# A change to a kernel

A Trainium2 kernel in raw Bass. Each change is traced through the code before it is run; then its result is given, and at the end why.

## The kernel

This version passes the check below. Parts that the changes do not touch are left out, as marked.

~~~python
from contextlib import ExitStack
import concourse.bass as bass
from concourse import mybir
F32 = mybir.dt.float32
F32R = mybir.dt.float32r
BF16 = mybir.dt.bfloat16
I16 = mybir.dt.int16
I32 = mybir.dt.int32
U32 = mybir.dt.uint32
ALU = mybir.AluOpType
ACT = mybir.ActivationFunctionType
AX = mybir.AxisListType
P = 128
QD = 32
NQ = P // QD
QMAX = 127.0
CLIP = 1e-5
RMS_EPS = 1e-6
def adaln_ffn_moe(nc, x, cond, taps, rms_w, WkT, WoT, gamma, beta, w1T, w2T, w3T, Wr, We, be, out):
    B, S, D = x.shape
    FF = w1T.shape[1]
# ... lines 22 to 24 left out
    NT = TOK // P
    TB = S // P
    BLK = 8
    NBLK = B * BLK
    KD = D // P
    KF = FF // P
    CH = 512
    NC = FF // CH
    NI = D // NQ
# ... lines 34 to 40 left out
    UN = 4
# ... lines 42 to 46 left out
    with ctx:
        def sem(name):
            return ctx.enter_context(nc.semaphore(name))
        def dram(name, shape):
            return nc.dram_tensor(name, shape, F32, kind="Internal").ap()
        proj_d = dram("proj_scratch", (B, D))
# ... lines 53 to 58 left out
        def place(name, at, shape, dt=F32):
            n = 4 if dt in (F32, F32R) else 2
            size = n
            for s in shape[1:]:
                size *= s
            assert at >= 0 and at + size // 4 <= words, (name, at, size, words)
            return nc.alloc_sbuf_tensor_at(name, list(shape), dt, offset=base + 4 * at)
        a_x, a_w12, a_w3, a_T = 0, NT * D, NT * D + KD * FF, NT * D + KD * FF + KF * D // 2
        a_h = a_T + NI * WIN
        X = place("X", a_x, [P, NT, D])
        XP = place("XP", a_x, [P, NBLK, NI])
        W12 = place("W12", a_w12, [P, KD, 2 * FF], BF16)
        W3 = place("W3", a_w3, [P, KF, D], BF16)
        T = place("T", a_T, [P, NI, WIN])
        stage0 = place("stage0", a_T, [P, 4, FF])
        stage1 = place("stage1", a_h, [P, 4, FF])
        H = [place(f"H{i}", a_h + FF * i, [P, FF]) for i in range(2)]
# ... lines 76 to 79 left out
        Ih = place("Ih", a + FF + 2 * CH, [P, FF], I16)
        BD = [place(f"BD{i}", a_h + 2 * GI * P * i, [P, 2, GI, P]) for i in range(2)]
        a_s = a_h + 4 * FF
# ... lines 83 to 85 left out
        PJ = [place(f"PJ{i}", a_s + D * (4 + i), [P, D]) for i in range(2)]
        X1 = [place(f"X1{i}", a_s + D * (6 + i), [P, D]) for i in range(2)]
        WkS = place("WkS", a_s, [P, KD, D])
        WoS = place("WoS", a_s + KD * D, [P, KD, D])
        a = a_s + 8 * D
        Iy = place("Iy", a, [P, D], I16)
        Qy = [place(f"Qy{i}", a + D // 2 * (1 + i), [P, D], BF16) for i in range(2)]
        QyT = [place(f"QyT{i}", a + D // 2 * (3 + i), [P, KD, P], BF16) for i in range(2)]
        a += D // 2 * 5
        GAM = place("GAM", a, [P, D])
        BET = place("BET", a + D, [P, D])
        JUNK = place("JUNK", a + 2 * D, [P, FF], BF16)
        TMP = place("TMP", a + 2 * D, [P, FF], I16)
        a += 2 * D + FF // 2
        TZ = place("TZ", a, [P, KD, PADW])
# ... lines 101 to 107 stand in the diff
        QB = place("QB", a_w3 + 3 * D, [P, D])
        PROJ = place("PROJ", a_w3 + 4 * D, [P, D])
        KJ = place("KJ", a_w3 + 5 * D, [P, D])
# ... lines 111 to 114 left out
        MSK = place("MSK", a_w3 + 7 * D + 3 * P, [P, B])
        AMX = place("AMX", a_w3 + 7 * D + 3 * P + B, [P, B])
        ATT = place("ATT", a_w3 + 7 * D + 3 * P + 2 * B, [P, KD * B])
        DOT, KSS, KRS, SCO, ATC = (sm[:, 64 + i:65 + i] for i in range(5))
        GMX, GSM = sm[0:1, 70:70 + B], EROW[:, 2 * P:2 * P + B]
        def col(i):
            return [sm[:, 2 * i + t:2 * i + t + 1] for t in range(2)]
        YMS, YR, YM, YO, YI, YQ, OG, OU = (col(i) for i in range(8))
        HMS, HR, HM, HO, HI, HQ, OD, RSTD = (col(8 + i) for i in range(8))
        MV = [sm[:, 32 + 2 * t:34 + 2 * t] for t in range(2)]
# ... lines 125 to 130 stand in the diff
        def where(e):
            return (e + E // 2) % E
        WRAW = [place(f"WRAW{e}", (2 * where(e) + 1) * NEXP, [P, KD, D]) for e in range(E)]
# ... lines 134 to 138 left out
        ZH = [place(f"ZH{i}", a_h + D * (UN + i), [P, KD, P], F32R) for i in range(2)]
# ... lines 140 to 165 left out
        SA, SB = LG, L2
# ... lines 167 to 179 left out
        TE, ENDA, ENDB, STA = (place(n, a + E * (1 + i), [P, E]) for i, n in enumerate(("TE", "ENDA", "ENDB", "STA")))
# ... lines 181 to 188 left out
        PS = ctx.enter_context(nc.psum_tensor("PS", [P, 8, CH], F32))
# ... lines 190 to 194 left out
        x_in = [sem(f"x_in{i}") for i in range(8)]
        att_in, wo_in, norm_in, taps_in, taps_out = sem("att_in"), sem("wo_in"), sem("norm_in"), sem("taps_in"), sem("taps_out")
        w_in = [[sem(f"w_in{w}_{c}") for c in range(4)] for w in range(3)]
        T_in, proj_out = sem("T_in"), sem("proj_out")
        pj_in = [sem(f"pj_in{t}") for t in range(2)]
        x1_out = [sem(f"x1_out{t}") for t in range(2)]
        xp_in, z_out = sem("xp_in"), sem("z_out")
        const = sem("const")
        repr_sum, repr_ev, repr_T, repr_Tev, keys_done = sem("repr_sum"), sem("repr_ev"), sem("repr_T"), sem("repr_Tev"), sem("keys_done")
        rwq_done, kss_done, dot_done, krs_done = sem("rwq_done"), sem("kss_done"), sem("dot_done"), sem("krs_done")
        sco_done, row_done, soft_v, soft_e, colT_done = sem("sco_done"), sem("row_done"), sem("soft_v"), sem("soft_e"), sem("colT_done")
        att_v, att_pe, att_copy, proj_pe, proj_ev = sem("att_v"), sem("att_pe"), sem("att_copy"), sem("proj_pe"), sem("proj_ev")
        att_pool = sem("att_pool")
        w_abs, w_tot, w_step, w_round, w_tern = (sem(n) for n in ("w_abs", "w_tot", "w_step", "w_round", "w_tern"))
        sum_done, stats_done, mv_done, gam_done, y_done, ymax_done = (sem(n) for n in ("sum_done", "stats_done", "mv_done", "gam_done", "y_done", "ymax_done"))
        ysq_done, rstd_done, yo_done, yi_done, yq_done = (sem(n) for n in ("ysq_done", "rstd_done", "yo_done", "yi_done", "yq_done"))
        yint_done, yqt_done, tr1_done, qyt_done = (sem(n) for n in ("yint_done", "yqt_done", "tr1_done", "qyt_done"))
        pool_a = sem("pool_a")
# ... lines 213 to 218 stand in the diff
        route_in, route_v, route_e = sem("route_in"), sem("route_v"), sem("route_e")
        route_p, cnt_done, pre_done = sem("route_p"), sem("cnt_done"), sem("pre_done")
        oh_done, tab_done, slots_done = sem("oh_done"), sem("tab_done"), sem("slots_done")
        we_in = [sem(f"we_in{e}") for e in range(E // 2)]
        wh_done, wl_pool, wl_dve, be_in = sem("wh_done"), sem("wl_pool"), sem("wl_dve"), sem("be_in")
        ix_done = sem("ix_done")
        zr_in = [sem(f"zr_in{i}") for i in range(UN)]
        y_out = [sem(f"y_out{i}") for i in range(UN)]
        trz_done, zh_done, zl_done, exp_done, ys_done = (sem(n) for n in ("trz_done", "zh_done", "zl_done", "exp_done", "ys_done"))
        x1c_in, yc_in = ([sem(f"{n}{i}") for i in range(NGR // 2)] for n in ("x1c_in", "yc_in"))
        out_done = sem("out_done")
        mix_a, mix_done = sem("mix_a"), sem("mix_done")
        block = ctx.enter_context(nc.Block())
        def over_tiles(eng, slot):
            for n in range(2 * TB):
                slot(n, n % TB, n == 0, False)
            with eng.Fori(2, B - 1) as b:
                for t in range(TB):
# ... lines 237 to 242 stand in the diff
            for m in range(UN):
                slot(m, m, True, False)
            with eng.Fori(1, MT // UN - 1) as g:
                for i in range(UN):
                    slot(g * UN + i, i, False, False)
            for m in range(MT - UN, MT):
                slot(m, m % UN, False, True)
# ... lines 250 to 274 stand in the diff
                    sp.wait_ge(sum_done, n - 1)
                b = n // TB if isinstance(n, int) else (n - t) // TB
                sp.dma_start(PJ[t][:], bass.AP(proj_d.tensor, b * D, [[0, P], [1, D]])).then_inc(pj_in[t], 16)
            def store_x1(n, t):
                sp.wait_ge(x1_done, n + 1)
                sp.dma_start(x1_d[bass.ds(n * P, P), :], X1[t][:]).then_inc(x1_out[t], 16)
            def load_xp(b):
                for t in range(TB):
                    sp.wait_ge(x1_out[t], 16 * b + 16)
                for j in range(NQ):
                    src = bass.AP(x1_d.tensor, b * S * D + j * NI, [[D, QD], [QD * D, BLK], [1, NI]])
# ... lines 286 to 300 stand in the diff
                load_xp(b - 1)
                load_pj(b * TB + 3, 1)
                store_x1(b * TB, 0)
            store_x1(NT - 3, 1)
            load_xp(B - 2)
            store_x1(NT - 2, 0)
            store_x1(NT - 1, 1)
            load_xp(B - 1)
# ... lines 309 to 311 left out
            sp.wait_ge(u_done, NC * NT)
# ... lines 313 to 319 left out
            with sp.Fori(0, B) as b:
                for j in range(NQ):
                    dst = bass.AP(z_d.tensor, b * S * D + j * NI, [[D, QD], [QD * D, BLK], [1, NI]])
                    sp.dma_start(dst, XP[QD * j:QD * j + QD, bass.ds(b * BLK, BLK), :]).then_inc(z_out, 16)
            sp.dma_start(BEB[:].rearrange("p e d -> p (e d)"), bass.AP(be.tensor, 0, [[0, P], [1, E * D]])).then_inc(be_in, 16)
            sp.wait_ge(zc_done, NT)
            sp.wait_ge(z_out, 16 * NQ * B)
# ... lines 327 to 344 left out
        def _(pool):
            pool.memset(ONES[:], 1.0).then_inc(const, 1)
            pool.memset(SELW[:], 1.0).then_inc(const, 1)
            pool.memset(MHALF, -0.5).then_inc(const, 1)
            pool.memset(TZ[:], 0.0).then_inc(const, 1)
            pool.wait_ge(const, 4)
            pool.affine_select(out=IDF[:], in_=ONES[:], compare_op=ALU.is_equal, fill=0.0, base=0,
                               pattern=[[-1, P]], channel_multiplier=1).then_inc(const, 1)
            pool.affine_select(out=SELW[:], in_=SELW[:], compare_op=ALU.is_ge, fill=0.0, base=QD * (P - NQ),
                               pattern=[[-QD, 2 * P - NQ]], channel_multiplier=1).then_inc(const, 1)
            pool.affine_select(out=MSK[:], in_=ONES[:, 0:B], compare_op=ALU.is_ge, fill=0.0, base=0,
                               pattern=[[-BLK, B]], channel_multiplier=1).then_inc(const, 1)
            pool.wait_ge(const, 7)
            pool.affine_select(out=SELW[:], in_=SELW[:], compare_op=ALU.is_ge, fill=0.0, base=QD - 1 - QD * (P - NQ),
                               pattern=[[QD, 2 * P - NQ]], channel_multiplier=-1)
            pool.affine_select(out=MSK[:], in_=MSK[:], compare_op=ALU.is_ge, fill=0.0, base=BLK - 1,
                               pattern=[[BLK, B]], channel_multiplier=-1)
            pool.tensor_copy(IDB[:], IDF[:]).then_inc(const, 1)
            pool.wait_ge(kss_done, 1)
            pool.tensor_scalar(KRS, KSS, 1.0 / D, RMS_EPS, ALU.mult, ALU.add).then_inc(att_pool, 1)
            pool.wait_ge(att_pool, 1)
            pool.tensor_tensor(KRS, KRS, MHALF, ALU.pow).then_inc(krs_done, 1)
            def reg(value):
                return value if isinstance(value, int) else pool.to_reg(value)
            def rstd(n, t):
# ... lines 370 to 443 stand in the diff
            for t in range(TB):
                pool.wait_ge(x1_out[t], 16 * B)
            pool.iota(IOE[:].bitcast(I32), pattern=[[0, NT], [1, E]], base=0, channel_multiplier=0).then_inc(route_p, 1)
# ... lines 447 to 456 left out
            pool.wait_ge(z_out, 16 * NQ * B)
            def gather(m, i, n_ix):
# ... lines 459 to 462 left out
                pool.tensor_copy(IXG[i][:], IDG[:, bass.ds(m, 1)]).then_inc(ix_done, 1)
# ... lines 464 to 467 left out
            def scatter(m, i, n_ix):
# ... lines 469 to 474 left out
                pool.tensor_copy(IXS[i][:], IDS[:, bass.ds(m, 1)]).then_inc(ix_done, 1)
# ... lines 476 to 482 left out
            def slot(m, i, first, last):
                ahead = UN - 1
                if not last or m + ahead < MT:
                    gather(m + ahead, (i + ahead) % UN, 2 * m + ahead)
                    scatter(m, i, 2 * m + ahead + 1)
                else:
                    scatter(m, i, MT + m)
# ... lines 490 to 526 stand in the diff
                nc.scalar.copy(QyT[t][:].rearrange("p k m -> p (k m)"), TY[:, 0:D]).then_inc(qyt_done, 1)
            def silu(n, t, c):
# ... lines 529 to 535 stand in the diff
            def evac_tr2(n):
                for h in range(2):
                    act.wait_ge(tr2_done, 2 * n + h + 1)
# ... lines 539 to 549 stand in the diff
                if not first:
# ... lines 551 to 561 stand in the diff
                for h in range(2):
                    for m in range(GI // 4):
                        act.wait_ge(conv_done, (2 * gg + h) * (GI // 4) + m + 1)
                        bk = bank[(h * (GI // 4) + m)]
                        nc.scalar.copy(XP[:, :, bass.ds((2 * gg + h) * GI + 4 * m, 4)],
                                       bk.rearrange("p (i a) -> p a i", i=4)).then_inc(z_done, 1)
            act.wait_ge(z_done, 4 * NG)
            def z_copy(n, t):
                if not early(n):
                    act.wait_ge(zt_pe, n - 1)
                nc.scalar.copy(ZC[t][:].rearrange("p q c -> p (q c)"),
                               XP[:, bass.ds(n * NQ, NQ), :].rearrange("p q c -> p (q c)")).then_inc(zc_done, 1)
            for t in range(TB):
                act.wait_ge(x1_out[t], 16 * B)
# ... lines 576 to 582 left out
            for e in range(E):
                act.wait_ge(we_in[e % (E // 2)], 16 * (2 * e // E + 1))
                if e == 4:
                    act.wait_ge(z_out, 16 * NQ * B)
# ... lines 587 to 594 left out
            for g in range(NGR):
                act.wait_ge(mix_done, UN * (g + 1))
                dst = out.rearrange("b s d -> (b s) d")[UN * P * g:UN * P * g + UN * P, :].rearrange("(u p) d -> p u d", p=P)
                act.dma_start(dst, X1C[:, UN * g:UN * g + UN, :]).then_inc(out_done, 16)
            act.wait_ge(out_done, 16 * NGR)
        @block.vector
# ... lines 601 to 628 stand in the diff
            dve.wait_ge(kss_done, 1)
            dve.wait_ge(rwq_done, 1)
            nc.vector.tensor_tensor_reduce(QB[:], bank[5], RW[:], 1.0, 0.0, ALU.mult, ALU.add, DOT).then_inc(dot_done, 1)
# ... lines 632 to 636 left out
            nc.vector.tensor_reduce(GMX, row, AX.X, ALU.max).then_inc(soft_v, 1)
# ... lines 638 to 643 left out
            nc.vector.tensor_reduce(GSM, ee, AX.X, ALU.add).then_inc(soft_v, 1)
# ... lines 645 to 647 left out
            nc.vector.tensor_tensor(ROWS[:].rearrange("o (b k) -> o b k", k=BLK), ee,
                                    GMX.rearrange("o (b k) -> o b k", k=1).broadcast_to([1, B, BLK]),
                                    ALU.mult).then_inc(soft_v, 1)
            dve.wait_ge(colT_done, 1)
            nc.vector.tensor_copy(ATC, bank[7][:, P:P + 1]).then_inc(att_v, 1)
# ... lines 653 to 659 stand in the diff
                                        PJ[t][:], ALU.add).then_inc(sum_done, 1)
                dve.wait_ge(sum_done, n + 1)
                nc.vector.bn_stats(BS[t], SUM[t][:]).then_inc(stats_done, 1)
            def front_2(n, t):
                dve.wait_ge(norm_in, 32)
                dve.wait_ge(stats_done, n + 1)
                nc.vector.bn_aggr(MV[t], BS[t]).then_inc(mv_done, 1)
                dve.wait_ge(mv_done, n + 1)
                nc.vector.scalar_tensor_tensor(out=SUM[t][:], in0=SUM[t][:], scalar=MV[t][:, 0:1], in1=GAM[:],
                                               op0=ALU.subtract, op1=ALU.mult).then_inc(gam_done, 1)
            def front_3(n, t):
                dve.wait_ge(gam_done, n + 1)
                dve.wait_ge(rstd_done, n + 1)
                if not early(n):
                    dve.wait_ge(ysq_done, n - 1)
                nc.vector.scalar_tensor_tensor(out=Y[t][:], in0=SUM[t][:], scalar=RSTD[t], in1=BET[:],
                                               op0=ALU.mult, op1=ALU.add).then_inc(y_done, 1)
                dve.wait_ge(y_done, n + 1)
                nc.vector.tensor_reduce(YM[t], Y[t][:], AX.X, ALU.max, apply_absolute_value=True).then_inc(ymax_done, 1)
            def front_4(n, t):
                dve.wait_ge(yo_done, n + 1)
                nc.vector.reciprocal(YI[t], YO[t]).then_inc(yi_done, 1)
            def front_5(n, t):
                dve.wait_ge(yq_done, n + 1)
                nc.vector.tensor_scalar(Iy[:], Y[t][:], YQ[t], QMAX, ALU.mult, ALU.min).then_inc(yint_done, 1)
                dve.wait_ge(yint_done, n + 1)
                if not early(n):
                    dve.wait_ge(tr1_done, n - 1)
                nc.vector.tensor_copy(Qy[t][:], Iy[:]).then_inc(yqt_done, 1)
            def h_mul(n, t, c):
                p = NC * n + c
# ... lines 691 to 701 stand in the diff
                dve.wait_ge(hq_done, n + 1)
                nc.vector.tensor_scalar(Ih[:], H[t][:], HQ[t], QMAX, ALU.mult, ALU.min).then_inc(hint_done, 1)
                dve.wait_ge(hint_done, n + 1)
                if not (isinstance(n, int) and n == 0):
                    dve.wait_ge(tr2_done, 2 * n)
                nc.vector.tensor_copy(Qh[:], Ih[:]).then_inc(qh_done, 1)
            def x1_add(n, t):
# ... lines 709 to 743 stand in the diff
            nc.vector.memset(BD[0][:], 0.0).then_inc(bd_zero, 1)
            dve.wait_ge(bd_zero, 2)
            dve.wait_ge(T_in, 16 * NQ)
            def spread(g, h, first):
                if not first:
# ... lines 749 to 759 left out
            for t in range(TB):
                dve.wait_ge(x1_out[t], 16 * B)
# ... lines 762 to 796 left out
            nc.vector.tensor_tensor(CNT[:], OH1[:], OH2[:], ALU.add).then_inc(cnt_done, 1)
# ... lines 798 to 809 left out
            src, dst, d = SA, SB, 1
            while d < NT:
                nc.vector.tensor_copy(dst[:, 0:d, :], src[:, 0:d, :])
                v(nc.vector.tensor_tensor(dst[:, d:NT, :], src[:, d:NT, :], src[:, 0:NT - d, :], ALU.add))
                src, dst, d = dst, src, 2 * d
# ... lines 815 to 818 left out
            src, dst, d = ENDA, ENDB, 1
            while d < E:
                nc.vector.tensor_copy(dst[:, 0:d], src[:, 0:d])
                v(nc.vector.tensor_tensor(dst[:, d:E], src[:, d:E], src[:, 0:E - d], ALU.add))
                src, dst, d = dst, src, 2 * d
# ... lines 824 to 865 left out
            nc.vector.tensor_scalar(IDG[:], TTOK[:], -float(P), 0.0, ALU.add, ALU.max).then_inc(slots_done, 1)
# ... lines 867 to 877 left out
            def slot(m, i, first, last):
# ... lines 879 to 882 left out
                if not first:
                    dve.wait_ge(y_out[i], 16 * (m // UN) if isinstance(m, int) else 4 * (m - i))
                nc.vector.tensor_tensor(YS[i][:], bank[i], BEB[:, bass.ds(e, 1), :].rearrange("p o d -> p (o d)"),
                                        ALU.add).then_inc(ys_done, 1)
            over_slots(dve, slot)
            for g in range(NGR):
# ... lines 889 to 892 left out
                for u in range(UN):
                    n = UN * g + u
                    nc.vector.scalar_tensor_tensor(out=X1C[:, n, :], in0=yc[0][:, u, :], scalar=P1[:, n:n + 1], in1=X1C[:, n, :],
                                                   op0=ALU.mult, op1=ALU.add).then_inc(mix_a, 1)
                for u in range(UN):
                    n = UN * g + u
                    dve.wait_ge(mix_a, n + 1)
                    nc.vector.scalar_tensor_tensor(out=X1C[:, n, :], in0=yc[1][:, u, :], scalar=P2[:, n:n + 1], in1=X1C[:, n, :],
                                                   op0=ALU.mult, op1=ALU.add).then_inc(mix_done, 1)
        @block.tensor
        def _(pe):
            pe.wait_ge(const, 8)
            for n in range(NT):
# ... lines 906 to 908 left out
                i = nc.tensor.matmul(bank[5], SELW[:, o:o + P], X[:, n, :], start=(n == 0), stop=(n == NT - 1))
            i.then_inc(repr_sum, 1)
            def weight_total(w):
                pe.wait_ge(w_abs, 4 * w + 4)
                if w:
# ... lines 914 to 920 stand in the diff
            i.then_inc(repr_T, 1)
            pe.wait_ge(repr_Tev, 1)
            pe.wait_ge(att_in, 48)
            for k in range(KD):
                i = nc.tensor.matmul(bank[5], RT[:, k, :], WkS[:, k, :], start=(k == 0), stop=(k == KD - 1))
# ... lines 926 to 931 left out
            for k in range(KD):
                i = nc.tensor.matmul(bank[7][:, 256 + B * k:256 + B * k + B], R[:, P * k:P * k + P], AMX[:],
# ... lines 934 to 936 left out
            pe.wait_ge(wo_in, 16)
            for k in range(KD):
# ... lines 939 to 946 stand in the diff
                    pe.wait_ge(qyt_done, n)
                for k in range(KD):
                    i = nc.tensor.transpose(TY[:, P * k:P * k + P], Qy[t][:, P * k:P * k + P], IDB[:])
                i.then_inc(tr1_done, 1)
            def up(n, t, c):
# ... lines 952 to 957 stand in the diff
                for k in range(KD):
                    i = nc.tensor.matmul(GP[c % 2], QyT[t][:, k, :], W12[:, k, CH * c:CH * c + CH],
                                         start=(k == 0), stop=(k == KD - 1))
                i.then_inc(g_done, 1)
                if free:
                    pe.wait_ge(hm_done, p - 1)
                for k in range(KD):
                    i = nc.tensor.matmul(UP[c % 2], QyT[t][:, k, :], W12[:, k, FF + CH * c:FF + CH * c + CH],
                                         start=(k == 0), stop=(k == KD - 1))
                i.then_inc(u_done, 1)
            def turn_h(n):
                pe.wait_ge(qh_done, n + 1)
                for h in range(2):
                    if not (isinstance(n, int) and n == 0):
                        pe.wait_ge(qt_done, 2 * n + h - 1)
                    for k in range(KF // 2):
                        kk = KF // 2 * h + k
                        i = nc.tensor.transpose(TR[h][:, P * k:P * k + P], Qh[:, P * kk:P * kk + P], IDB[:])
                    i.then_inc(tr2_done, 1)
# ... lines 977 to 1000 stand in the diff
            pe.wait_ge(xp_in, 16 * NQ * B)
            pe.wait_ge(x1_done, NT)
            def conv(g, h, first):
                pe.wait_ge(bd_done, g + 1)
                for i in range(GI):
                    m = i // 4
                    if i % 4 == 0 and not first:
# ... lines 1008 to 1059 left out
            def turn_r(m, i, early):
                t = i % 2
                pe.wait_ge(zr_in[i], 16 * (m // UN + 1) if isinstance(m, int) else 4 * (m - i) + 16)
# ... lines 1063 to 1114 left out
~~~

## The check

Each version is built for the chip and then run in the instruction-level simulator with its race detector on. The run must end, and the outputs must be finite and agree with the reference within bounds. A version can fail by a data race, a semaphore race, a deadlock, NaN or inf, wrong values, a read of memory that it has not written, or a refusal by the build. The simulator fills memory that was never written with NaN and refuses most reads of bytes that still belong to an earlier tile.

## Change 1, to the kernel above

~~~diff
--- before.py
+++ after.py
@@ -101,7 +101,7 @@
         a += KD * PADW
         IDF = place("IDF", a, [P, P])
         IDB = place("IDB", a + P, [P, P], BF16)
-        sm = place("sm", a + P + P // 2, [P, 96])
+        sm = place("sm", a + P + P // 2, [P, 112])
         R = place("R", a_w3, [P, D])
         RT = place("RT", a_w3 + D, [P, KD, P])
         RW = place("RW", a_w3 + 2 * D, [P, D])
@@ -125,6 +125,10 @@
         BS = [sm[:, 36 + 6 * t:42 + 6 * t] for t in range(2)]
         WSUM, WMEAN, WSC = ([sm[:, 48 + 3 * i + w:49 + 3 * i + w] for w in range(3)] for i in range(3))
         MHALF = sm[:, 57:58]
+        HMC = [sm[:, 96 + NC * t:96 + NC * t + NC] for t in range(2)]
+        HSA, HSB = ([sm[:, 104 + 2 * i + t:105 + 2 * i + t] for t in range(2)] for i in range(2))
+        OUF = [sm[:, 108 + t:109 + t] for t in range(2)]
+        PA, PH = 7, 6
         WPART = place("WPART", a_w3 + 7 * D + 3 * P + 2 * B + KD * B, [P, 12])
         NEXP = KD * D
         W2 = place("W2", 0, [P, E, 2, KD, D], F32R)
@@ -213,6 +217,7 @@
         g_done, u_done, silu_done, hm_done = (sem(n) for n in ("g_done", "u_done", "silu_done", "hm_done"))
         hsq_done, hmax_done, ho_done, hi_done, hq_done = (sem(n) for n in ("hsq_done", "hmax_done", "ho_done", "hi_done", "hq_done"))
         pool_h = sem("pool_h")
+        hmc_done = sem("hmc_done")
         hint_done, qh_done, tr2_done, qt_done, down_done, x1_done = (sem(n) for n in ("hint_done", "qh_done", "tr2_done", "qt_done", "down_done", "x1_done"))
         bd_zero, bd_done, conv_done, z_done = sem("bd_zero"), sem("bd_done"), sem("conv_done"), sem("z_done")
         zc_done, zt_pe, zt_done, lg_done = sem("zc_done"), sem("zt_pe"), sem("zt_done"), sem("lg_done")
@@ -237,6 +242,8 @@
                     slot(b * TB + t, t, False, False)
             for t in range(TB):
                 slot(NT - TB + t, t, False, t == TB - 1)
+        def there(n):
+            return not isinstance(n, int) or n < NT
         def early(n):
             return isinstance(n, int) and n < 2
         def over_slots(eng, slot):
@@ -250,25 +257,29 @@
         EP = 5
         @block.sync
         def _(sp):
-            sp.dma_start(RW[:], bass.AP(rms_w.tensor, 0, [[0, P], [1, D]])).then_inc(att_in, 16)
-            sp.dma_start(QB[:], bass.AP(cond.tensor, D, [[0, P], [1, D]])).then_inc(att_in, 16)
-            for i in range(8):
+            def load_x(i):
                 w = NT // 8
                 sp.dma_start(X[:, w * i:w * i + w, :], x.rearrange("b (u p) d -> p (b u) d", p=P)[:, w * i:w * i + w, :]) \
                     .then_inc(x_in[i], 16)
+            for i in range(4):
+                load_x(i)
+            sp.dma_start(RW[:], bass.AP(rms_w.tensor, 0, [[0, P], [1, D]])).then_inc(att_in, 16)
+            sp.dma_start(QB[:], bass.AP(cond.tensor, D, [[0, P], [1, D]])).then_inc(att_in, 16)
+            sp.dma_start(WkS[:], WkT.rearrange("(k p) d -> p k d", p=P)).then_inc(att_in, 16)
+            for i in range(4, 8):
+                load_x(i)
+            sp.dma_start(WoS[:], WoT.rearrange("(k p) d -> p k d", p=P)).then_inc(wo_in, 16)
+            for w, (wT, st) in enumerate(((w1T, stage0), (w2T, stage1))):
+                for c in range(KD):
+                    sp.dma_start(st[:, c, :], wT[P * c:P * c + P, :]).then_inc(w_in[w][c], 16)
             sp.dma_start(GAM[:], bass.AP(gamma.tensor, 0, [[0, P], [1, D]])).then_inc(norm_in, 16)
             sp.dma_start(BET[:], bass.AP(beta.tensor, 0, [[0, P], [1, D]])).then_inc(norm_in, 16)
             sp.wait_ge(const, 8)
             sp.dma_start(TZ[:, :, WIN - K:WIN], taps.rearrange("(k p) u -> p k u", p=P)).then_inc(taps_in, 16)
+            sp.wait_ge(proj_ev, 1)
+            sp.dma_start(proj_d, PROJ[0:B, :]).then_inc(proj_out, 16)
             sp.wait_ge(taps_in, 16)
             sp.dma_start(taps_d.rearrange("(k p) u -> p k u", p=P), TZ[:]).then_inc(taps_out, 16)
-            sp.wait_ge(w_tern, 4)
-            for c in range(4):
-                kc = KF // 4
-                sp.dma_start(stage0[:, c, :], w3T.rearrange("(k p) d -> p k d", p=P)[:, kc * c:kc * c + kc, :]) \
-                    .then_inc(w_in[2][c], 16)
-            sp.wait_ge(proj_ev, 1)
-            sp.dma_start(proj_d, PROJ[0:B, :]).then_inc(proj_out, 16)
             sp.wait_ge(proj_out, 16)
             def load_pj(n, t):
                 if not early(n):
@@ -286,15 +297,19 @@
                     sp.dma_start(XP[QD * j:QD * j + QD, bass.ds(b * BLK, BLK), :], src).then_inc(xp_in, 16)
             load_pj(0, 0)
             load_pj(1, 1)
+            for c in range(4):
+                kc = KF // 4
+                sp.wait_ge(w_tern, 2 * c + 1)
+                sp.dma_start(stage0[:, :, CH * c:CH * c + CH], w3T.rearrange("(k p) d -> p k d", p=P)[:, kc * c:kc * c + kc, :]) \
+                    .then_inc(w_in[2][c], 16)
+            load_pj(2, 0)
             sp.wait_ge(w_tern, 12)
             sp.wait_ge(taps_out, 16)
             for j in range(NQ):
                 src = bass.AP(taps_d.tensor, j * NI * PADW, [[1, QD], [PADW, NI], [1, WIN]])
                 sp.dma_start(T[QD * j:QD * j + QD, :, :], src).then_inc(T_in, 16)
-            for t in range(TB):
-                load_pj(2 + t, t)
-                if t:
-                    store_x1(0, 0)
+            load_pj(3, 1)
+            store_x1(0, 0)
             with sp.Fori(1, B - 1) as b:
                 load_pj(b * TB + 2, 0)
                 store_x1(b * TB - 1, 1)
@@ -370,74 +385,81 @@
                 nth = reg(n + 1)
                 pool.wait_ge(const, 8)
                 pool.wait_ge(mv_done, nth)
-                pool.tensor_scalar(RSTD[t], MV[t][:, 1:2], 1.0, RMS_EPS, ALU.mult, ALU.add).then_inc(pool_a, 1)
-                pool.wait_ge(pool_a, 7 * n + 1)
+                pool.tensor_scalar(RSTD[t], MV[t][:, 1:2], RMS_EPS, None, ALU.add).then_inc(pool_a, 1)
+                pool.wait_ge(pool_a, PA * n + 1)
                 pool.tensor_tensor(RSTD[t], RSTD[t], MHALF, ALU.pow).then_inc(rstd_done, 1)
             def y_scales(n, t):
                 nth = reg(n + 1)
-                step5 = reg(7 * n + 4)
-                step6 = reg(7 * n + 5)
+                step4 = reg(PA * n + 3)
+                step5 = reg(PA * n + 4)
                 pool.wait_ge(const, 8)
                 pool.wait_ge(ysq_done, nth)
                 pool.tensor_scalar(YR[t], YMS[t], 1.0 / D, RMS_EPS, ALU.mult, ALU.add).then_inc(pool_a, 1)
-                pool.wait_ge(pool_a, 7 * n + 2)
+                pool.wait_ge(pool_a, PA * n + 2)
                 pool.tensor_tensor(YR[t], YR[t], MHALF, ALU.pow).then_inc(pool_a, 1)
-                pool.wait_ge(pool_a, 7 * n + 3)
+                pool.wait_ge(const, 8)
+                pool.wait_ge(pool_a, step4)
                 pool.wait_ge(ymax_done, nth)
-                pool.tensor_tensor(YO[t], YR[t], YM[t], ALU.mult).then_inc(pool_a, 1)
+                pool.tensor_scalar(YO[t], YM[t], YR[t], CLIP, ALU.mult, ALU.max).then_inc(pool_a, 1)
                 pool.wait_ge(const, 8)
                 pool.wait_ge(pool_a, step5)
-                pool.tensor_scalar(YO[t], YO[t], CLIP, None, ALU.max).then_inc(pool_a, 1)
-                pool.wait_ge(const, 8)
-                pool.wait_ge(pool_a, step6)
                 pool.tensor_scalar(YO[t], YO[t], 1.0 / QMAX, None, ALU.mult).then_inc(yo_done, 1)
                 pool.wait_ge(yi_done, n + 1)
                 pool.tensor_tensor(YQ[t], YR[t], YI[t], ALU.mult).then_inc(yq_done, 1)
+            def y_units(n, t):
+                step7 = reg(PA * n + 6)
                 if not early(n):
                     pool.wait_ge(silu_done, NC * (n - 1))
-                    pool.wait_ge(pool_h, 7 * (n - 1))
+                    pool.wait_ge(pool_h, PH * (n - 1))
                 pool.wait_ge(yo_done, n + 1)
-                pool.wait_ge(w_step, 9)
+                pool.wait_ge(w_step, 6)
                 pool.tensor_tensor(OG[t], YO[t], WMEAN[0], ALU.mult).then_inc(pool_a, 1)
                 pool.tensor_tensor(OU[t], YO[t], WMEAN[1], ALU.mult).then_inc(pool_a, 1)
+                pool.wait_ge(const, 8)
+                pool.wait_ge(pool_a, step7)
+                pool.tensor_scalar(OUF[t], OU[t], 1.0 / FF, None, ALU.mult).then_inc(pool_a, 1)
             def h_scales(n, t):
                 nth = reg(n + 1)
-                y_steps = reg(7 * (n + 1))
-                step2 = reg(7 * n + 1)
-                step6 = reg(7 * n + 5)
-                step7 = reg(7 * n + 6)
+                squares = reg(2 * n + 2)
+                y_steps = reg(PA * (n + 1))
+                step2 = reg(PH * n + 1)
+                step5 = reg(PH * n + 4)
+                step6 = reg(PH * n + 5)
                 pool.wait_ge(const, 8)
-                pool.wait_ge(hsq_done, nth)
+                pool.wait_ge(hsq_done, squares)
                 pool.wait_ge(pool_a, y_steps)
-                pool.tensor_scalar(HR[t], HMS[t], OU[t], OU[t], ALU.mult, ALU.mult).then_inc(pool_h, 1)
+                pool.tensor_scalar(HR[t], HSA[t], HSB[t], OU[t], ALU.add, ALU.mult).then_inc(pool_h, 1)
                 pool.wait_ge(const, 8)
                 pool.wait_ge(pool_h, step2)
-                pool.tensor_scalar(HR[t], HR[t], 1.0 / FF, RMS_EPS, ALU.mult, ALU.add).then_inc(pool_h, 1)
-                pool.wait_ge(pool_h, 7 * n + 2)
+                pool.tensor_scalar(HR[t], HR[t], OUF[t], RMS_EPS, ALU.mult, ALU.add).then_inc(pool_h, 1)
+                pool.wait_ge(pool_h, PH * n + 2)
                 pool.tensor_tensor(HR[t], HR[t], MHALF, ALU.pow).then_inc(pool_h, 1)
-                pool.wait_ge(pool_h, 7 * n + 3)
+                pool.wait_ge(pool_h, PH * n + 3)
                 pool.tensor_tensor(HR[t], HR[t], OU[t], ALU.mult).then_inc(pool_h, 1)
-                pool.wait_ge(pool_h, 7 * n + 4)
-                pool.wait_ge(hmax_done, n + 1)
-                pool.tensor_tensor(HO[t], HR[t], HM[t], ALU.mult).then_inc(pool_h, 1)
+                pool.wait_ge(const, 8)
+                pool.wait_ge(pool_h, step5)
+                pool.wait_ge(hmax_done, nth)
+                pool.tensor_scalar(HO[t], HM[t], HR[t], CLIP, ALU.mult, ALU.max).then_inc(pool_h, 1)
                 pool.wait_ge(const, 8)
                 pool.wait_ge(pool_h, step6)
-                pool.tensor_scalar(HO[t], HO[t], CLIP, None, ALU.max).then_inc(pool_h, 1)
-                pool.wait_ge(const, 8)
-                pool.wait_ge(pool_h, step7)
                 pool.tensor_scalar(HO[t], HO[t], 1.0 / QMAX, None, ALU.mult).then_inc(ho_done, 1)
                 pool.wait_ge(hi_done, n + 1)
                 pool.tensor_tensor(HQ[t], HR[t], HI[t], ALU.mult).then_inc(hq_done, 1)
                 if not early(n):
                     pool.wait_ge(x1_done, n - 1)
+                pool.wait_ge(w_step, 9)
                 pool.tensor_tensor(OD[t], HO[t], WMEAN[2], ALU.mult).then_inc(pool_h, 1)
-            rstd(0, 0)
-            y_scales(0, 0)
+            for n in range(2):
+                rstd(n, n)
+                y_scales(n, n)
+                y_units(n, n)
             def slot(n, t, first, last):
-                if not last:
-                    rstd(n + 1, 1 - t)
-                    y_scales(n + 1, 1 - t)
+                if there(n + 2):
+                    rstd(n + 2, t)
+                    y_scales(n + 2, t)
                 h_scales(n, t)
+                if there(n + 2):
+                    y_units(n + 2, t)
             over_tiles(pool, slot)
             pool.wait_ge(x1_done, NT)
             pool.memset(BD[1][:], 0.0).then_inc(bd_zero, 1)
@@ -490,37 +512,37 @@
             over_slots(pool, slot)
         @block.scalar
         def _(act):
-            act.dma_start(WkS[:], WkT.rearrange("(k p) d -> p k d", p=P)).then_inc(att_in, 16)
-            for w, (wT, st) in enumerate(((w1T, stage0), (w2T, stage1))):
-                for c in range(KD):
-                    act.dma_start(st[:, c, :], wT[P * c:P * c + P, :]).then_inc(w_in[w][c], 16)
-            act.dma_start(WoS[:], WoT.rearrange("(k p) d -> p k d", p=P)).then_inc(wo_in, 16)
-            def weight_abs(w):
+            def weight_abs(w, c, out):
                 st = stage1 if w == 1 else stage0
-                for c in range(4):
-                    act.wait_ge(w_in[w][c], 16)
-                    if w or c:
-                        act.wait_ge(w_abs, 4 * w + c)
-                    nc.scalar.activation(PS[:, 0:4, :].rearrange("p a c -> p (a c)"), st[:, c, :], ACT.Abs,
-                                         accum_out=WPART[:, 4 * w + c:4 * w + c + 1]).then_inc(w_abs, 1)
-            weight_abs(0)
-            weight_abs(1)
+                act.wait_ge(w_in[w][c], 16)
+                if w or c:
+                    act.wait_ge(w_abs, 4 * w + c)
+                src = stage0[:, :, CH * c:CH * c + CH] if w == 2 else st[:, c, :]
+                nc.scalar.activation(out, src, ACT.Abs, accum_out=WPART[:, 4 * w + c:4 * w + c + 1]).then_inc(w_abs, 1)
+            UNUSED = PS[:, 0:4, :].rearrange("p a c -> p (a c)")
             act.wait_ge(repr_T, 1)
             nc.scalar.copy(RT[:].rearrange("p k m -> p (k m)"), bank[7]).then_inc(repr_Tev, 1)
+            weight_abs(0, 0, UNUSED)
             act.wait_ge(keys_done, 1)
             nc.scalar.activation(KJ[:], bank[5], ACT.Square, accum_out=KSS).then_inc(kss_done, 1)
             act.wait_ge(soft_v, 2)
             nc.scalar.activation(EROW[:, P:2 * P], EROW[:, 0:P], ACT.Exp).then_inc(soft_e, 1)
+            weight_abs(0, 1, UNUSED)
             act.wait_ge(att_pe, 1)
             nc.scalar.copy(ATT[:], bank[7][:, 256:256 + KD * B]).then_inc(att_copy, 1)
+            weight_abs(0, 2, UNUSED)
+            weight_abs(0, 3, UNUSED)
             act.wait_ge(proj_pe, 1)
             nc.scalar.copy(PROJ[0:B, :], bank[4][0:B, :]).then_inc(proj_ev, 1)
-            weight_abs(2)
+            for c in range(4):
+                weight_abs(1, c, UNUSED)
             def square_y(n, t):
                 act.wait_ge(y_done, n + 1)
                 if not early(n):
                     act.wait_ge(yq_done, n - 1)
-                    act.wait_ge(hsq_done, n - 1)
+                    act.wait_ge(hsq_done, 2 * n - 2)
+                elif n:
+                    act.wait_ge(ysq_done, 1)
                 nc.scalar.activation(JUNK[:, 0:D], Y[t][:], ACT.Square, accum_out=YMS[t]).then_inc(ysq_done, 1)
             def evac_tr1(n, t):
                 act.wait_ge(tr1_done, n + 1)
@@ -529,7 +551,7 @@
                 p = NC * n + c
                 act.wait_ge(g_done, p + 1)
                 if c == 0:
-                    act.wait_ge(pool_a, 7 * (n + 1))
+                    act.wait_ge(pool_a, PA * (n + 1))
                 if not (isinstance(n, int) and n == 0 and c < 2):
                     act.wait_ge(hm_done, p - 1)
                 nc.scalar.activation(SG[c % 2][:], GP[c % 2], ACT.Silu, scale=OG[t]).then_inc(silu_done, 1)
@@ -539,11 +561,19 @@
                     k = KF // 2
                     nc.scalar.copy(QT[:, k * h:k * h + k, :].rearrange("p k m -> p (k m)"), TR[h]).then_inc(qt_done, 1)
             def square_h(n, t):
-                act.wait_ge(hm_done, NC * (n + 1))
-                act.wait_ge(ysq_done, n + 2 if not (isinstance(n, int) and n == NT - 1) else NT)
-                nc.scalar.activation(JUNK[:], H[t][:], ACT.Square, accum_out=HMS[t]).then_inc(hsq_done, 1)
+                act.wait_ge(hm_done, NC * n + NC - 1)
+                act.wait_ge(ysq_done, n + 2 if there(n + 2) else NT)
+                if isinstance(n, int) and n == 1:
+                    act.wait_ge(w_abs, 12)
+                if not early(n):
+                    act.wait_ge(hq_done, n - 1)
+                most = FF - CH
+                nc.scalar.activation(JUNK[:, 0:most], H[t][:, 0:most], ACT.Square, accum_out=HSA[t]).then_inc(hsq_done, 1)
+                act.wait_ge(hm_done, NC * n + NC)
+                nc.scalar.activation(JUNK[:, most:FF], H[t][:, most:FF], ACT.Square, accum_out=HSB[t]).then_inc(hsq_done, 1)
             square_y(0, 0)
             evac_tr1(0, 0)
+            square_y(1, 1)
             def slot(n, t, first, last):
                 silu(n, t, 0)
                 silu(n, t, 1)
@@ -551,11 +581,16 @@
                     evac_tr2(n - 1)
                 silu(n, t, 2)
                 silu(n, t, 3)
-                if not last:
-                    square_y(n + 1, 1 - t)
+                if there(n + 1):
+                    evac_tr1(n + 1, 1 - t)
                 square_h(n, t)
-                if not last:
-                    evac_tr1(n + 1, 1 - t)
+                if there(n + 2):
+                    square_y(n + 2, t)
+                if first:
+                    act.wait_ge(ysq_done, 3)
+                    act.wait_ge(hsq_done, 2)
+                    for c in range(4):
+                        weight_abs(2, c, JUNK[:].rearrange("p (k c) -> p k c", k=4))
             over_tiles(act, slot)
             evac_tr2(NT - 1)
             with act.Fori(0, NG // 2) as gg:
@@ -601,28 +636,28 @@
         def _(dve):
             dve.wait_ge(att_in, 48)
             nc.vector.tensor_tensor(RW[:], RW[:], QB[:], ALU.mult).then_inc(rwq_done, 1)
-            def ternary(w):
+            def mean(w):
                 dve.wait_ge(w_tot, w + 1)
-                if w == 2:
-                    dve.wait_ge(ysq_done, 1)
                 nc.vector.tensor_reduce(WSUM[w], bank[6][:, 4 * w:4 * w + 4], AX.X, ALU.add).then_inc(w_step, 1)
                 dve.wait_ge(w_step, 3 * w + 1)
                 nc.vector.tensor_scalar(WMEAN[w], WSUM[w], 1.0 / WCOUNT, CLIP, ALU.mult, ALU.max).then_inc(w_step, 1)
                 dve.wait_ge(w_step, 3 * w + 2)
                 nc.vector.reciprocal(WSC[w], WMEAN[w]).then_inc(w_step, 1)
                 dve.wait_ge(w_step, 3 * w + 3)
-                st = stage1 if w == 1 else stage0
-                for c in range(4):
-                    if w == 2:
-                        dst = W3[:].rearrange("p k d -> p (k d)")[:, FF * c:FF * c + FF]
-                    else:
-                        dst = W12[:, c, FF * w:FF * w + FF]
-                    if w or c:
-                        dve.wait_ge(w_tern, 4 * w + c)
-                    nc.vector.tensor_scalar(TMP[:], st[:, c, :], WSC[w], 1.0, ALU.mult, ALU.min).then_inc(w_round, 1)
-                    dve.wait_ge(w_round, 4 * w + c + 1)
-                    nc.vector.tensor_scalar(dst, TMP[:], -1.0, None, ALU.max).then_inc(w_tern, 1)
-            ternary(0)
+            chunks = [0]
+            def ternary(w, c):
+                src = (stage1 if w == 1 else stage0)[:, :, CH * c:CH * c + CH]
+                if w == 2:
+                    dst = W3[:, KF // 4 * c:KF // 4 * (c + 1), :]
+                else:
+                    dst = W12[:, :, FF * w + CH * c:FF * w + CH * c + CH]
+                rounded = (Ih if w == 2 else TMP)[:].rearrange("p (k c) -> p k c", k=4)
+                if chunks[0]:
+                    dve.wait_ge(w_tern, chunks[0])
+                nc.vector.tensor_scalar(rounded, src, WSC[w], 1.0, ALU.mult, ALU.min).then_inc(w_round, 1)
+                chunks[0] += 1
+                dve.wait_ge(w_round, chunks[0])
+                nc.vector.tensor_scalar(dst, rounded, -1.0, None, ALU.max).then_inc(w_tern, 1)
             dve.wait_ge(repr_sum, 1)
             nc.vector.tensor_copy(R[:], bank[5]).then_inc(repr_ev, 1)
             dve.wait_ge(keys_done, 1)
@@ -653,7 +688,10 @@
             dve.wait_ge(att_v, 1)
             dve.wait_ge(const, 8)
             nc.vector.tensor_scalar(AMX[:], MSK[:], ATC, None, ALU.mult).then_inc(att_v, 1)
-            ternary(1)
+            mean(0)
+            mean(1)
+            ternary(0, 0)
+            ternary(1, 0)
             def front_1(n, t):
                 dve.wait_ge(pj_in[t], 16 * (n // 2 + 1) if isinstance(n, int) else 8 * (n - t) + 16)
                 nc.vector.tensor_tensor(SUM[t][:], X[:, n, :] if isinstance(n, int) else X[:, bass.ds(n, 1), :].rearrange("p o d -> p (o d)"),
@@ -691,11 +729,15 @@
                 dve.wait_ge(u_done, p + 1)
                 dve.wait_ge(silu_done, p + 1)
                 if not early(n) and c == 0:
-                    dve.wait_ge(hsq_done, n - 1)
+                    dve.wait_ge(hsq_done, 2 * n - 2)
                 nc.vector.tensor_tensor(H[t][:, CH * c:CH * c + CH], SG[c % 2][:], UP[c % 2], ALU.mult).then_inc(hm_done, 1)
-            def h_max(n, t):
-                dve.wait_ge(hm_done, NC * (n + 1))
-                nc.vector.tensor_reduce(HM[t], H[t][:], AX.X, ALU.max, apply_absolute_value=True).then_inc(hmax_done, 1)
+            def h_max(n, t, c):
+                dve.wait_ge(hm_done, NC * n + c + 1)
+                nc.vector.tensor_reduce(HMC[t][:, c:c + 1], H[t][:, CH * c:CH * c + CH], AX.X, ALU.max,
+                                        apply_absolute_value=True).then_inc(hmc_done, 1)
+                if c == NC - 1:
+                    dve.wait_ge(hmc_done, NC * (n + 1))
+                    nc.vector.tensor_reduce(HM[t], HMC[t], AX.X, ALU.max).then_inc(hmax_done, 1)
             def h_quant(n, t):
                 dve.wait_ge(ho_done, n + 1)
                 nc.vector.reciprocal(HI[t], HO[t]).then_inc(hi_done, 1)
@@ -709,35 +751,51 @@
                 dve.wait_ge(down_done, n + 1)
                 if not early(n):
                     dve.wait_ge(x1_out[t], 16 * ((n - t) // 2) if isinstance(n, int) else 8 * (n - t))
-                dve.wait_ge(pool_h, 7 * (n + 1))
+                dve.wait_ge(pool_h, PH * (n + 1))
                 xn = X[:, n, :] if isinstance(n, int) else X[:, bass.ds(n, 1), :].rearrange("p o d -> p (o d)")
                 nc.vector.scalar_tensor_tensor(out=X1[t][:], in0=DN, scalar=OD[t], in1=xn,
                                                op0=ALU.mult, op1=ALU.add).then_inc(x1_done, 1)
             dve.wait_ge(norm_in, 32)
             front_1(0, 0)
             front_2(0, 0)
+            ternary(0, 1)
             front_3(0, 0)
+            ternary(1, 1)
             front_4(0, 0)
             front_5(0, 0)
-            ternary(2)
+            for c in (2, 3):
+                for w in range(2):
+                    ternary(w, c)
+            front_1(1, 1)
+            front_2(1, 1)
+            front_3(1, 1)
+            front_4(1, 1)
             def slot(n, t, first, last):
+                ahead = there(n + 2)
                 h_mul(n, t, 0)
-                if not last:
-                    front_1(n + 1, 1 - t)
+                if there(n + 1):
+                    front_5(n + 1, 1 - t)
+                h_max(n, t, 0)
                 h_mul(n, t, 1)
-                if not last:
-                    front_2(n + 1, 1 - t)
+                if ahead:
+                    front_1(n + 2, t)
+                h_max(n, t, 1)
                 h_mul(n, t, 2)
-                if not last:
-                    front_3(n + 1, 1 - t)
+                if ahead:
+                    front_2(n + 2, t)
+                h_max(n, t, 2)
                 h_mul(n, t, 3)
-                if not last:
-                    front_4(n + 1, 1 - t)
-                h_max(n, t)
-                if not last:
-                    front_5(n + 1, 1 - t)
+                h_max(n, t, 3)
+                if ahead:
+                    front_3(n + 2, t)
                 h_quant(n, t)
-                if not first:
+                if ahead:
+                    front_4(n + 2, t)
+                if first:
+                    mean(2)
+                    for c in range(4):
+                        ternary(2, c)
+                else:
                     x1_add(n - 1, 1 - t)
             over_tiles(dve, slot)
             x1_add(NT - 1, 1)
@@ -914,7 +972,6 @@
                     pe.wait_ge(w_step, 3 * w - 2)
                 nc.tensor.matmul(bank[6][:, 4 * w:4 * w + 4], ONES[:], WPART[:, 4 * w:4 * w + 4],
                                  start=True, stop=True).then_inc(w_tot, 1)
-            weight_total(0)
             pe.wait_ge(repr_ev, 1)
             for k in range(KD):
                 i = nc.tensor.transpose(bank[7][:, P * k:P * k + P], R[:, P * k:P * k + P], IDF[:])
@@ -939,8 +996,8 @@
                 i = nc.tensor.matmul(bank[4][0:B, :], ATT[:, B * k:B * k + B], WoS[:, k, :],
                                      start=(k == 0), stop=(k == KD - 1))
             i.then_inc(proj_pe, 1)
+            weight_total(0)
             weight_total(1)
-            weight_total(2)
             def turn_y(n, t):
                 pe.wait_ge(yqt_done, n + 1)
                 if not (isinstance(n, int) and n == 0):
@@ -952,6 +1009,8 @@
                 p = NC * n + c
                 if c == 0:
                     pe.wait_ge(qyt_done, n + 1)
+                if isinstance(n, int) and n == 0:
+                    pe.wait_ge(w_tern, 2 * c + 2)
                 free = not (isinstance(n, int) and n == 0 and c < 2)
                 if free:
                     pe.wait_ge(silu_done, p - 1)
@@ -977,24 +1036,27 @@
             def down(n):
                 if not (isinstance(n, int) and n == 0):
                     pe.wait_ge(x1_done, n)
+                else:
+                    pe.wait_ge(w_tern, 12)
                 for k in range(KF):
                     if k % (KF // 2) == 0:
                         pe.wait_ge(qt_done, 2 * n + k // (KF // 2) + 1)
                     i = nc.tensor.matmul(DN, QT[:, k, :], W3[:, k, :], start=(k == 0), stop=(k == KF - 1))
                 i.then_inc(down_done, 1)
             turn_y(0, 0)
-            pe.wait_ge(w_tern, 12)
             def slot(n, t, first, last):
                 up(n, t, 0)
                 up(n, t, 1)
+                if isinstance(n, int) and n == 1:
+                    weight_total(2)
                 if not first:
                     turn_h(n - 1)
                 up(n, t, 2)
                 up(n, t, 3)
+                if there(n + 1):
+                    turn_y(n + 1, 1 - t)
                 if not first:
                     down(n - 1)
-                if not last:
-                    turn_y(n + 1, 1 - t)
             over_tiles(pe, slot)
             turn_h(NT - 1)
             down(NT - 1)
~~~

### Trace

**Step 1. Hunks in order.**
- `sm` grows from 96 to 112 columns. New views are `HMC` (96..103), `HSA`/`HSB` (104..107) and `OUF` (108, 109), with `PA, PH = 7, 6`.
- Semaphore `hmc_done` and helper `there(n)` are added.
- SP: the loads are reordered. w3 now arrives in `stage0[:, :, CH*c:...]` after `w_tern >= 2c+1`. `load_pj(2, 0)` comes before the `w_tern >= 12` wait.
- Pool: `y_units` is split out, h_scales has six steps, and the slot runs `rstd(n+2)`, `y_scales(n+2)`, `h_scales(n)`, `y_units(n+2)`.
- ACT: weight_abs runs per chunk, abs of w3 goes into `JUNK`, square_h is in two parts, and square_y runs two tiles ahead.
- - DVE: `mean` is split out of `ternary`, whose chunks use `TMP`, or `Ih` for w=2. They are interleaved with the front stages. `h_max` runs per chunk, and the slot order is new.
- PE: weight_total moves, up(0, c) waits on w_tern, and turn_y goes before down.

**Step 2. New columns of sm.** The old views end at column 68 for ATC and at `70 + B` for GMX. That GMX view could reach column 96 or beyond only for B above 26, and B is not printed. GMX is used in the softmax, before the first HMC write, on the same engine. The growth is 64 bytes. What sits after `sm` is in left-out lines.

**Step 3. Shapes.** D = 512 and FF = 2048 fit `KD` chunks of `P` rows in four stage planes, with CH = 512. This gives KD=4, KF=16, NC=4. The w3 slice is [128, 4, 512] and the stage slice is [128, 4, 512], so they match. `W3[:, 4c:4c+4, :]` is [128, 4, 512], the same shape as `rounded`. `HMC` needs 4 columns for each t, so 96..103 suffices.

**Step 4. Does w3 overwrite stage0 too early?** The w_tern order is (0,0)=1, (1,0)=2, (0,1)=3, (1,1)=4, (0,2)=5, (1,2)=6, (0,3)=7, (1,3)=8. SP waits for 1, 3, 5, 7, which is exactly ternary(0, c) for the column range being loaded. The abs reads of w1 lie before `w_tot`, through `pe.wait_ge(w_abs, 4 * w + 4)`. `dve.wait_ge(w_tot, w + 1)` closes this.

**Step 5. Does the first tile overwrite stage1?** H0 is plane 0 of stage1. Its column c is written by DVE in program order after all of ternary(1, *). `Ih` at `a + FF + 2*CH` leaves 2*CH words for the two SG buffers, though their line is left out. up(0, c) waits for `2 * c + 2`. Any SG placement on a plane start therefore has columns c that are already consumed. Nothing printed contradicts this.

**Step 6. Who shares TMP's bytes?** The printed lines are `JUNK = place("JUNK", a + 2 * D, [P, FF], BF16)` and `TMP = place("TMP", a + 2 * D, [P, FF], I16)`. They have one address and one size, 4096 bytes per partition. ACT writes `JUNK[:, 0:D]` in square_y, which is the first 1024 bytes, or plane k=0 of `rounded`. The question is whether a ternary that uses TMP can run beside a square_y.

DVE prologue: front_1(0), front_2(0), ternary(0,1), front_3(0), ternary(1,1), front_4(0), front_5(0).
- ternary(0,1) ends before `y_done` is raised, since front_3 follows it in DVE order. It is ordered.
- front_3(0) raises `y_done` to 1. It then waits for it and runs the YM reduction.
- ACT, parked at `act.wait_ge(y_done, n + 1)`, starts `activation(JUNK[:, 0:D], Y[0], Square)` and raises `ysq_done`.
- ternary(1,1) has chunks[0]=3, so it waits `w_tern >= 3`, which is DVE's own semaphore. It writes all of TMP. It then waits `w_round >= 4`, again its own, and reads TMP.

No wait there names ysq_done or anything after it. The first DVE wait that implies ysq_done is front_4's `dve.wait_ge(yo_done, n + 1)`, which comes after ternary(1,1). The removed block had `if w == 2: dve.wait_ge(ysq_done, 1)` for exactly this overlap. Moving w=2 to Ih covers only w=2. Both engines therefore write the same 1024 bytes unordered, and DVE's read of TMP is exposed as well.

The timing is also close. On trn2 both a 512-element reduction and a 512-element ACTIVATE take roughly 0.6 to 0.7 µs by the Trainium skill's engine formulas (VectorE: DVE Perf Modes; ScalarE: Activation LUTs). The DVE write begins about when ACT is finishing.

**Step 7. Later TMP uses.** ternary(0,2) to (1,3) follow front_4(0), hence yo_done, hence the Pool's `ysq_done` wait. square_y(1) needs y_done=2 from front_3(1), which comes after all of them. Only ternary(1,1) is open.

**Step 8. Ih in ternary(2, *).** It follows the Qh copy of tile 0. Between them `mean(2)` waits on w_step values raised by later DVE work, so that read is finished.

**Step 9. Abs of w3 and w_tot=3.** ACT slot 0 waits ysq_done 3 and hsq_done 2 before weight_abs(2) reuses JUNK. PE reaches weight_total(2) in slot 1, after up(1, 1, 1). That needs silu_done 4 and hm_done 4, which tile 0 supplies. Its result feeds DVE's mean(2) at the end of slot 0. On its own this part advances if ACT gets through square_y(2), which needs y_done=3.

**Step 10. Pool and DVE in slot 0.** Pool order is rstd(2), y_scales(2), h_scales(0). y_scales(2) ends with `pool.wait_ge(yi_done, n + 1)`, a wait for 3. DVE raises yi_done in front_4(0), front_4(1) and front_4(2). The DVE slot has `h_quant(n, t)` and only then `front_4(n + 2, t)`. h_quant(0) begins with `dve.wait_ge(ho_done, n + 1)`, a wait for 1. ho_done is raised only inside h_scales(0), which Pool issues after y_scales(2). Pool waits for DVE's front_4(2), and DVE waits in front of it for Pool's h_scales(0). Both queues take waits in order and nothing else raises either semaphore. This cycle would stop the run in slot 0 on every schedule.

**Step 11. Remaining places.** The two squares per tile match `2n+2` and `2n-2`. Pool's PA steps count 1+3+3=7: rstd one, y_scales three (two for YR, one for YO), y_units three. PH steps are five before OD plus OD, making 6. The `step4` to `step7` values agree.

**Step 12. Weighing.** Two independent faults stand. The unordered JUNK/TMP accesses occur in the prologue, before any slot, and the missing ordering does not depend on timing. The Pool/DVE cycle is certain too but is reached later, in slot 0. A detector that reports as accesses happen should stop at ternary(1,1) against square_y(0). If it only reports accesses that really coincide, or reports after the run, the hang would be named instead. The forecast is the data race, with deadlock as the alternative.

Verdict before the run: it fails with a data race (chance of passing: 2 in 100).

### Result

The version failed with a data race.

~~~text
RaceCondition: Single-core race (core 0)
WRITE(JUNK_82) without proper synchronization with prior op WRITE(TMP_83) which is DVE instruction #31, but this WRITE is only synchronized with DVE instructions through #29.
Prior Instruction I-1896 : DVE TensorScalarPtr wait:S[w_tern]>=3 out=[dt.int16@TMP_83_set:[[2048, 128], [1, 2048]]] in=[dt.float32@stage1_55_set+512:[[8192, 128], [2048, 4], [1, 512]], dt.float32@sm_87_set+55:[[112, 128], [1, 1]], 1] op0=AluOpType.mult reverse0=False op1=AluOpType.min reverse1=False apply_transpose=False is_tensor_scalar_addr=False is_scalar_tensor_tensor=False is_tensor_tensor_scan=False negate_second_output=False  update:S[w_round]++1
Current Instruction I-1299 : ACT Activation wait:S[y_done]>=1 out=[dt.bfloat16@JUNK_82_set:[[2048, 128], [1, 512]], dt.float32@sm_87_set:[[112, 128], [1, 1]]] in=[dt.float32@Y0_67_set:[[512, 128], [1, 512]], 0, 1, 0] func=ActivationFunctionType.Square  update:S[ysq_done]++1
~~~

## Trying a fix

Step 6 found this race: DVE #31, waiting `w_tern>=3`, is ternary(1, 1); the current ACT write is square_y(0), synchronized only through DVE #29. DVE must wait for `ysq_done` 1. Step 10's cycle also needs front_4(n + 2) placed ahead of h_quant(n).

~~~diff
--- before.py
+++ after.py
@@ -761,4 +761,5 @@
             ternary(0, 1)
             front_3(0, 0)
+            dve.wait_ge(ysq_done, 1)
             ternary(1, 1)
             front_4(0, 0)
@@ -789,7 +790,6 @@
                 if ahead:
                     front_3(n + 2, t)
+                    front_4(n + 2, t)
                 h_quant(n, t)
-                if ahead:
-                    front_4(n + 2, t)
                 if first:
                     mean(2)
~~~

The wait orders all of ternary(1, 1)'s uses of TMP after square_y(0), which needs only y_done 1, already raised by front_3(0). In the slot, front_4(n + 2) needs square_y(n + 2), which follows square_h(n); neither needs h_quant(n), so Pool can reach h_scales(n). The remaining risk is a third fault hidden by these two, likely over left-out placements: the bank of `DN` and `TR` beside weight_total(2), or `Ih` beside stage1. Chance of passing: 80 in 100.

The patched version passed the check.

The run confirms that the patched version ends without a race or deadlock under the check; the patched version was not run on a chip. The added wait cures the race, giving up the overlap of `ternary(1, 1)` with `square_y(0, 0)`. Placing `front_4(n + 2, t)` before `h_quant(n, t)` breaks step 10's cycle on paper, but no run tested that hunk alone. The banks of `DN` and `TR` and the value of `a` in `Ih`'s line are left out, so those risks were guesses.

## Why change 1 failed

The rule comes from the message and the Trainium skill (Trainium Architecture — The Big Picture): unsynchronised accesses by two engines to the same SBUF bytes, at least one of them a write, are a hazard, whatever the two names for the bytes.

In the passing kernel `ternary(0)` and `ternary(1)` ran before `front_1(0, 0)`, so no square of Y had started. `ternary(2)` came after `front_5(0, 0)` and also waited for `ysq_done`.

A chip could be harmed: a late square could replace rounded weights before DVE reads them. How often was not measured.

The trace in hindsight. The forecast before the first run was right, and step 6 decided it: it named the exact pair and the missing `ysq_done` edge. The message gives the DVE write as the prior operation and the square as the current one, so it does not bear out step 6's estimate that DVE writes about when the square is finishing; the missing order did not rest on that estimate. The message agrees with step 3's D = 512 and FF = 2048.

Step 10's cycle was not run, but the failing code contains it: `y_scales(2, 0)` waits for `yi_done` 3 ahead of `h_scales(0, 0)`, while DVE waits for `ho_done` 1 ahead of `front_4(2, 0)`.

Steps 2 and 5 leaned on left-out placements: `sm`'s neighbour and SG; step 2 also left B's value open. The results name none of them.

To carry over. When chunks of one-time weight work are interleaved with per-tile stages, check every buffer whose bytes overlap those that another engine reads or writes, and find the chain of waits that orders each pair of accesses that the new order could let run together, unless both only read SBUF. Removing a guarded use does not guard the other uses.
